# A change to a kernel

A Trainium2 kernel in raw Bass. Each change is traced through the code before it is run; then its result is given, and at the end why.

## The inputs

From the reference program:

~~~python
kernel_name = 'mk_seq_postln_d1_jaxref_r8_bbe017'
_drawn_inputs = setup_inputs
def setup_inputs(seed: int=0):
    np.random.seed(seed)
    _w = jnp.asarray
    def _L0_attn_setup():
        import jax, jax.numpy as jnp
        import numpy as np
        B, L, D_IN, D_OUT, H = (4, 256, 128, 128, 16)
        DH = D_OUT // H
        EPS = 1e-06
        def _rmsnorm(x, w):
            var = jnp.mean(jnp.square(x), axis=-1, keepdims=True)
            return x * jax.lax.rsqrt(var + EPS) * w
        key = jax.random.key(seed)
        ks = jax.random.split(key, 12)
        s_in = 1.0 / np.sqrt(D_IN)
        s_out = 1.0 / np.sqrt(D_OUT)
        return {'x': jax.random.normal(ks[0], (B, L, D_IN), jnp.float32), 'Wq': jax.random.normal(ks[1], (D_OUT, D_IN), jnp.float32) * s_in, 'Wk': jax.random.normal(ks[2], (D_OUT, D_IN), jnp.float32) * s_in, 'Wv': jax.random.normal(ks[3], (D_OUT, D_IN), jnp.float32) * s_in, 'Wg': jax.random.normal(ks[4], (D_OUT, D_IN), jnp.float32) * s_in, 'Wb': jax.random.normal(ks[5], (D_OUT, D_IN), jnp.float32) * s_in, 'Wa': jax.random.normal(ks[6], (H, D_IN), jnp.float32) * s_in, 'dt_bias': jnp.ones((H,), jnp.float32), 'A_log': jnp.log(jax.random.uniform(ks[7], (H,), jnp.float32, 0.001, 16.0)), 'norm_w': jnp.ones((DH,), jnp.float32), 'Wo': jax.random.normal(ks[8], (D_OUT, D_OUT), jnp.float32) * s_out, 'bo': jnp.zeros((D_OUT,), jnp.float32)}
    _L0_attn_in = _L0_attn_setup()
    def _L0_ffn_setup():
        import jax, jax.numpy as jnp
        import numpy as np
        S, B, H, I, E = (64, 2, 128, 352, 8)
        key = jax.random.key(seed)
        ks = jax.random.split(key, 5)
        return {'hidden_states': jax.random.normal(ks[0], (S, B, H), dtype=jnp.float32), 'router_w': jax.random.normal(ks[1], (E, H), dtype=jnp.float32) * 0.02, 'gate_w': jax.random.normal(ks[2], (E, I, H), dtype=jnp.float32) * 0.02, 'up_w': jax.random.normal(ks[3], (E, I, H), dtype=jnp.float32) * 0.02, 'down_w': jax.random.normal(ks[4], (E, H, I), dtype=jnp.float32) * 0.02}
    _L0_ffn_in = _L0_ffn_setup()
    _d = {'L0_attn_x': _L0_attn_in['x'], 'L0_attn_Wq': _L0_attn_in['Wq'], 'L0_attn_Wk': _L0_attn_in['Wk'], 'L0_attn_Wv': _L0_attn_in['Wv'], 'L0_attn_Wg': _L0_attn_in['Wg'], 'L0_attn_Wb': _L0_attn_in['Wb'], 'L0_attn_Wa': _L0_attn_in['Wa'], 'L0_attn_dt_bias': _L0_attn_in['dt_bias'], 'L0_attn_A_log': _L0_attn_in['A_log'], 'L0_attn_norm_w': _L0_attn_in['norm_w'], 'L0_attn_Wo': _L0_attn_in['Wo'], 'L0_attn_bo': _L0_attn_in['bo'], 'L0_ffn_router_w': _L0_ffn_in['router_w'], 'L0_ffn_gate_w': _L0_ffn_in['gate_w'], 'L0_ffn_up_w': _L0_ffn_in['up_w'], 'L0_ffn_down_w': _L0_ffn_in['down_w']}
    _x0 = _d['L0_attn_x']
    _d['L0_attn_x'] = jax.random.normal(jax.random.fold_in(jax.random.key(seed), 1), (16, 512, 128), dtype=_x0.dtype)
    del _x0
    return _d
def setup_inputs(seed=0):
    import zlib
    import numpy as np
    out = dict(_drawn_inputs(seed))
    spreads = {'L0_attn_dt_bias': (1.0, 0.6), 'L0_attn_norm_w': (1.0, 0.2), 'L0_attn_bo': (0.0, 0.1)}
    factors = {'L0_ffn_router_w': 6.232,
     'L0_ffn_gate_w': 5.903,
     'L0_ffn_up_w': 5.862,
     'L0_ffn_down_w': 5.863}
    for name, (base, spread) in spreads.items():
        noise = np.random.default_rng([zlib.crc32(name.encode()), seed]).standard_normal(out[name].shape)
        drawn = base * np.exp(spread * noise) if base else spread * noise
        out[name] = jnp.asarray(drawn.astype(out[name].dtype))
    for name, factor in factors.items():
        out[name] = (out[name] * factor).astype(out[name].dtype)
    return out
~~~

## The kernel

This version passes the check below. Parts that the changes do not touch are left out, as marked.

~~~python
from contextlib import ExitStack
import concourse.bass as bass
from concourse import mybir
F32 = mybir.dt.float32
I32 = mybir.dt.int32
ALU = mybir.AluOpType
ACT = mybir.ActivationFunctionType
AX = mybir.AxisListType.X
P = 128
NB, L, D = 16, 512, 128
H, DH = 16, 8
T, C = 32, 4
NW, NCH = L // T, T // C
WN = NB * T
NN = NB * NCH
TW = WN // P
NT = NW * TW
E, I = 8, 352
# ... lines 19 to 23 left out
HAS_PRE = (True, True, True, False, False)
HAS_CHAIN = (False, True, True, True, False)
HAS_POST = (False, False, True, True, True)
class Win:
    def __init__(self, i, par):
        self.i, self.par = i, par
# ... lines 30 to 32 left out
    def shift(self, n):
# ... lines 34 to 50 left out
def kind_of(win, first, last):
    return FIRST if first else LAST if last else FULL
def block_kernel(nc, t):
    ctx = ExitStack()
    with ctx:
        def sb(name, shape, dt=F32):
            return ctx.enter_context(nc.sbuf_tensor(name, shape, dt))
        def sem(name):
            return ctx.enter_context(nc.semaphore(name))
        def two(name, shape):
            return [sb(f"{name}{n}", shape) for n in range(2)]
        w_proj = sb("w_proj", [P, 6, D])
        w_a = sb("w_a", [P, H])
        w_o = sb("w_o", [P, D])
        w_r = sb("w_r", [P, E])
        ident = sb("ident", [P, P])
        heads = sb("heads", [P, P])
        heads_q = sb("heads_q", [P, P])
        heads_mean = sb("heads_mean", [P, P])
        below = sb("below", [P, P])
        ones = sb("ones", [P, P])
        bias_o = sb("bias_o", [1, D])
        iota_e = sb("iota_e", [P, E])
        iota_t = sb("iota_t", [1, MT])
        neg_a = sb("neg_a", [P, 1])
        norm_w = sb("norm_w", [P, 1])
        dt_row = sb("dt_row", [1, P])
# ... lines 78 to 84 stand in the diff
        stats = sb("stats", [P, TW, 6])
# ... lines 86 to 91 stand in the diff
            return att.enter_context(nc.sbuf_tensor(name, shape, F32))
        def two_a(name, shape):
            return [sa(f"{name}{n}", shape) for n in range(2)]
        x_ct = two_a("x_ct", [P, WN])
        x_tc = sa("x_tc", [P, TW * D])
        k_rep = two_a("k_rep", [P, DH, WN])
        q_rep = two_a("q_rep", [P, DH, WN])
        beta_v = two_a("beta_v", [P, WN])
        beta_gam = two_a("beta_gam", [P, WN])
        gam = two_a("gam", [P, WN])
        to_end = two_a("to_end", [P, C, NN])
        akk = two_a("akk", [P, 9, NN])
        aqk = two_a("aqk", [P, 10, NN])
        delta = two_a("delta", [P, C, NN])
        gate_in = sa("gate_in", [P, WN])
        gate = two_a("gate", [P, WN])
        zbg_r = sa("zbg_r", [P, 3, WN])
        zbg_a = sa("zbg_a", [P, 3, WN])
        alpha, beta, g_sig = (zbg_a[:, n, :] for n in range(3))
        spare = zbg_r[:, :, :].rearrange("p a (b n) -> p (a b) n", n=NN)
        kk, beta_near, beta_far = spare[:, 0:6, :], spare[:, 6:9, :], spare[:, 9:12, :]
        kq_s, kq_sq = sa("kq_s", [P, 2, WN]), sa("kq_sq", [P, 2, WN])
        k_s, q_s, q_scaled = kq_s[:, 0, :], kq_s[:, 1, :], kq_sq[:, 1, :]
        far = sa("far", [P, 3, NN])
        qk = sa("qk", [P, 10, NN])
        S = [sa(f"S{n}", [P, NB, DH]) for n in range(NS)]
# ... lines 118 to 123 left out
        y_prod = qk
# ... lines 125 to 129 left out
        psum = ctx.enter_context(nc.psum_tensor("banks", [P, 8, WN], F32))
        pb = [psum[:, n, :] for n in range(8)]
        zbg_ps, kq_ps = psum[:, 0:3, :], psum[:, 3:5, :]
        y_ps, post_ps = pb[5:7], pb[7]
        s_const = sem("s_const")
        s_setup = sem("s_setup")
        s_zero = sem("s_zero")
        s_xct = [sem(f"s_xct{n}") for n in range(2)]
        s_xtc = [sem(f"s_xtc{n}") for n in range(2)]
        s_kout, s_qout = sem("s_kout"), sem("s_qout")
        s_krep, s_qrep = ([sem(f"s_{n}rep{m}") for m in range(2)] for n in "kq")
        act, dve, pool, pe = (Steps(sem(f"s_{n}")) for n in ("act", "dve", "pool", "pe"))
        att.close()
        U = 4
        gate_we = sb("gate_we", [P, E, I])
        up_we = sb("up_we", [P, E, I])
        down_we = sb("down_we", [P, IC, E, D])
        top = sb("top", [P, NT])
        cand = sb("cand", [P, NT, E])
        one_hot = sb("one_hot", [P, NT, E])
        total = sb("total", [P, NT, E])
        before = sb("before", [P, NT, E])
# ... lines 152 to 158 stand in the diff
        expert_f = sb("expert_f", [1, MT])
        expert_at = sb("expert_at", [1, MT], I32)
        xs = [sb(f"xs{n}", [P, D]) for n in range(U)]
        ys = [sb(f"ys{n}", [P, D]) for n in range(U)]
        xs_t = two("xs_t", [P, P])
        silu = two("silu", [P, I])
        hid = two("hid", [P, IC * P])
        hid_t = two("hid_t", [P, IC, P])
        back_y = two("back_y", [P, TW, D])
        res_y = two("res_y", [P, TW, D])
        out_y = two("out_y", [P, TW, D])
        s_wexp = sem("s_wexp")
        s_route, s_count, s_pad = sem("s_route"), sem("s_count"), sem("s_pad")
        s_sorted, s_back = sem("s_sorted"), [sem(f"s_back{n}") for n in range(2)]
        s_xs, s_ys = ([sem(f"s_{m}{n}") for n in range(U)] for m in ("xs", "ys"))
        s_xturn, s_xt, s_up, s_silu, s_hid, s_hturn, s_ht, s_down, s_y = (
            sem(f"s_{n}") for n in ("xturn", "xt", "up", "silu", "hid", "hturn", "ht", "down", "y"))
        s_pad2, s_stat = sem("s_pad2"), sem("s_stat")
        s_sum, s_var, s_rstd, s_norm = (sem(f"s_{n}") for n in ("sum", "var", "rstd", "norm"))
        s_out = [sem(f"s_out{n}") for n in range(2)]
        turn_ps, hturn_ps, down_ps = pb[0], pb[1], pb[2]
# ... lines 180 to 186 stand in the diff
            def link(ins):
                nonlocal n
                n += 1
                ins.then_inc(s_route, 1)
                eng.wait_ge(s_route, n)
            def over_t(x):
                return x.unsqueeze(2).to_broadcast([P, NT, E])
            def over_e(x):
                return x.unsqueeze(1).to_broadcast([P, NT, E])
            link(v.tensor_reduce(top[:, :], logits[:, :, :], AX, ALU.max))
            link(v.tensor_tensor(cand[:, :, :], logits[:, :, :], over_t(top[:, :]), ALU.is_equal))
            link(v.scalar_tensor_tensor(cand[:, :, :], cand[:, :, :], -float(E), over_e(iota_e[:, :]), ALU.mult, ALU.add))
            link(v.tensor_reduce(top[:, :], cand[:, :, :], AX, ALU.min))
            link(v.tensor_tensor(one_hot[:, :, :], cand[:, :, :], over_t(top[:, :]), ALU.is_equal))
            eng.wait_ge(s_count, 2)
            link(v.tensor_copy(total[:, :, :].rearrange("p t e -> p (t e)"), pb[1][:, 0:NT * E]))
            for e in range(E):
                link(v.tensor_tensor_scan(before[:, :, e], ones[:, 0:NT], total[:, :, e], 0.0, ALU.mult, ALU.add))
            link(v.tensor_scalar(tiles_f[:, :], before[:, NT - 1, :], float(P - 1), None, ALU.add))
# ... lines 206 to 208 left out
            link(v.tensor_tensor_scan(tile_end[:, :], ones[:, 0:E], tiles_f[:, :], 0.0, ALU.mult, ALU.add))
            link(v.tensor_tensor(tiles_f[:, :], tile_end[:, :], tiles_f[:, :], ALU.subtract))
            link(v.tensor_scalar(tiles_f[:, :], tiles_f[:, :], float(P), None, ALU.mult))
# ... lines 212 to 214 left out
            link(v.tensor_tensor(before[:, :, :], before[:, :, :], one_hot[:, :, :], ALU.mult))
# ... lines 216 to 266 left out
        def finish_pe(eng):
# ... lines 268 to 272 left out
            mm(pb[1][:, 0:NT * E], ones[:, :], hot, start=True, stop=True).then_inc(s_count, 1)
# ... lines 274 to 288 left out
            def h_turn(i, u):
# ... lines 290 to 292 left out
                for c in range(IC):
                    last = tr(hturn_ps[:, c * P:(c + 1) * P], hid[par][:, c * P:(c + 1) * P], ident[:, :])
                last.then_inc(s_hturn, 1)
            def down(i, u):
# ... lines 297 to 300 left out
                for c in range(IC):
                    last = mm(down_ps[:, 0:D], hid_t[par][:, c, :],
                              down_we[:, c, :, :].rearrange("p e d -> p (e d)")[:, bass.ds(at, D)],
                              start=(c == 0), stop=(c == IC - 1))
                last.then_inc(s_down, 1)
# ... lines 306 to 316 left out
        def finish_act(eng):
            attention_done(eng)
            A = nc.scalar.activation
            def x_copy(i, u):
# ... lines 321 to 323 left out
                A(xs_t[par][:, :], turn_ps[:, 0:P], ACT.Copy).then_inc(s_xt, 1)
            def silu_of(i, u):
# ... lines 326 to 328 left out
                A(silu[par][:, :], g_ps[par][:, 0:I], ACT.Silu).then_inc(s_silu, 1)
            def h_copy(i, u):
# ... lines 331 to 333 left out
                A(hid_t[par][:, :, :].rearrange("p c n -> p (c n)"), hturn_ps[:, 0:IC * P], ACT.Copy).then_inc(s_ht, 1)
# ... lines 335 to 344 left out
            def norm(i, par):
                w = i * 2 + par
                eng.wait_ge(s_var, TW * (w + 1))
                A(rstd[:, :], mv[:, :, 1], ACT.Ln, bias=ln_eps[:, 0:1]).then_inc(s_rstd, 1)
                eng.wait_ge(s_rstd, 2 * w + 1)
                A(rstd[:, :], rstd[:, :], ACT.Exp, scale=-0.5).then_inc(s_rstd, 1)
# ... lines 351 to 367 left out
        def finish_dve(eng):
# ... lines 369 to 374 left out
            def hidden(i, u):
# ... lines 376 to 379 left out
                v.tensor_tensor(hid[par][:, 0:I], u_ps[par][:, 0:I], silu[par][:, :], ALU.mult).then_inc(s_hid, 1)
# ... lines 381 to 391 left out
            def norm(i, par):
# ... lines 393 to 397 left out
                for k in range(TW):
                    v.bn_stats(stats[:, k, :], res_y[par][:, k, :]).then_inc(s_stat, 1)
                eng.wait_ge(s_stat, TW * (w + 1))
                v.tensor_copy(settle[:, :], ones[:, 0:1])
                for k in range(TW):
                    v.bn_aggr(mv[:, k, :], stats[:, k, :]).then_inc(s_var, 1)
                eng.wait_ge(s_rstd, 2 * w + 2)
                at_least(eng, s_out[par], 16 * i)
                for k in range(TW):
                    v.tensor_scalar(out_y[par][:, k, :], res_y[par][:, k, :], mv[:, k, 0:1], rstd[:, k:k + 1],
                                    ALU.subtract, ALU.mult).then_inc(s_norm, 1)
                eng.wait_ge(s_norm, TW * (w + 1))
            token_windows(eng, norm)
        block = ctx.enter_context(nc.Block())
        def slots(tile):
            return tile.rearrange("p (n j) -> p j n", j=C)
# ... lines 414 to 423 left out
        class Body:
# ... lines 425 to 429 left out
            def step(self, label, ins):
                if self.dry:
                    self.steps.order[self.kind].append(label)
                else:
                    assert self.steps.order[self.kind][self.at] == label
                    ins().then_inc(self.steps.sem, 1)
                self.at += 1
            def wait(self, steps, label, back=0):
                if self.dry:
                    return
                kind, body = self.kind, self.win.w
                if back:
                    n = body if isinstance(body, int) else None
                    if n is None:
                        kind = FULL
                    else:
                        m = n - back
                        kind = PRE_ONLY if m == -1 else FIRST if m == 0 else LAST if m == NW - 1 else FULL
                        if m < -1:
                            return
                if label not in steps.order[kind]:
                    return
                self.eng.wait_ge(steps.sem, steps.value(label, kind, body - back))
# ... lines 453 to 458 left out
            def own(self):
                if self.dry or not self.at:
                    return
                label = self.steps.order[self.kind][self.at - 1]
                self.eng.wait_ge(self.steps.sem, self.steps.value(label, self.kind, self.win.w))
# ... lines 464 to 469 left out
        def pe_body(b):
            w = b.win
            pre, chain, post = HAS_PRE[b.kind], HAS_CHAIN[b.kind], HAS_POST[b.kind]
            nxt, prv = w.shift(1), w.shift(-1)
            mm, tr = nc.tensor.matmul, nc.tensor.transpose
            def project(label, n, out, bias=False):
                def go():
                    if bias:
                        mm(out, dt_row[:, :], ones[0:1, :].unsqueeze(1).to_broadcast([1, TW, P]), start=True, stop=False)
                    return mm(out, w_proj[:, n, :], x_ct[nxt.par][:, :], start=not bias, stop=True)
                b.step(label, go)
            def head_sum(label, src, out, ready, by=heads):
                b.wait(*ready)
                b.step(label, lambda: mm(out[:, 0:src.shape[1]], by[:, :], src, start=True, stop=True))
# ... lines 484 to 495 left out
            def y_deltas():
                b.wait(pool, "y_prod3")
# ... lines 498 to 506 left out
            def soft_sum(n, label):
                if n == 0:
                    b.wait(act, "zbg_ln")
                if n == 2:
                    b.wait(act, "gate_g")
                def go():
                    mm(zbg_ps[:, n, :], ident[:, :], zbg_r[:, n, :], start=True, stop=False)
                    return mm(zbg_ps[:, n, :], ident[:, :], zbg_a[:, n, :], start=False, stop=True)
                b.step(label, go)
            def y_mean():
                b.wait(act, "y_sq")
                b.wait(act, "logits", back=1)
                b.step("ms", lambda: mm(post_ps, heads_mean[:, :], y_sq[:, :], start=True, stop=True))
            def out_proj():
# ... lines 521 to 524 left out
                b.wait(pool, "ctx")
                def go():
                    mm(post_ps, ones[0:1, :], bias_o[0:1, :].unsqueeze(1).to_broadcast([1, TW, D]), start=False, stop=False, skip_group_check=True)
                    for i in range(TW):
                        last = mm(post_ps[:, i * D:(i + 1) * D], ctx_t[:, i * P:(i + 1) * P], w_o[:, :],
                                  start=False, stop=True, skip_group_check=True)
                    return last
                b.step("attn", go)
            def turn():
                b.wait(act, f"x1_{TW - 1}")
                def go():
                    for i in range(TW):
                        last = tr(post_ps[:, i * P:(i + 1) * P], x1[:, i, :], ident[:, :])
                    return last
                b.step("turn", go)
            def router():
                b.wait(act, "x1_ct")
                def go():
                    for i in range(TW):
                        last = mm(post_ps[:, i * E:(i + 1) * E], x1_ct[:, i, :], w_r[:, :], start=True, stop=True)
                    return last
                b.step("router", go)
            qkf = qk[:, :, :].rearrange("p s n -> p (s n)")
            kkf = kk.rearrange("p s n -> p (s n)")
# ... lines 549 to 562 stand in the diff
                b.wait(act, "kq_s")
                head_sum("nk", kq_sq[:, 0, :], kq_ps[:, 0, :], (act, "kq_sq"))
                head_sum("nq", kq_sq[:, 1, :], kq_ps[:, 1, :], (act, "kq_sq"), heads_q)
            if post:
                y_chunks(3, prv, back=1)
            if pre:
                soft_sum(0, "z_sum")
                soft_sum(1, "b_sum")
                soft_sum(2, "g_sum")
                b.wait(act, "alpha")
                project("v", 2, zbg_ps[:, 0, :])
            if post:
                y_deltas()
                y_mean()
            if chain:
                y_chunks(0, w)
            if post:
                out_proj()
# ... lines 581 to 596 stand in the diff
        def act_body(b):
            w = b.win
            pre, post = HAS_PRE[b.kind], HAS_POST[b.kind]
            nxt, prv = w.shift(1), w.shift(-1)
# ... lines 601 to 626 stand in the diff
                b.step("alpha", lambda: A(alpha, zbg_ps[:, 0, :], ACT.Exp, scale=neg_a[:, 0:1]))
                b.wait(pe, "b_sum")
                b.step("beta", lambda: A(beta, zbg_ps[:, 1, :], ACT.Exp, scale=-1.0))
                b.wait(pe, "g_sum")
                b.step("g_sig", lambda: A(g_sig, zbg_ps[:, 2, :], ACT.Exp, scale=-1.0))
                b.link("S", NCH - 1, back=1)
                b.wait(act, "alpha")
                b.step("gam0", lambda: A(slots(gam[nxt.par])[:, 0, :], slots(alpha)[:, 0, :], ACT.Copy))
                b.step("to_end2", lambda: A(to_end[nxt.par][:, 2, :], slots(alpha)[:, 3, :], ACT.Copy))
            if post:
                b.wait(pe, "y")
                b.wait(dve, "y_n", back=1)
                b.wait(pe, "router", back=1)
                b.step("y_sq", lambda: A(y_sq[:, :], y_ps[prv.par], ACT.Square))
                b.wait(pe, "ms")
                b.step("rms", lambda: A(y_sq[:, :], post_ps, ACT.Ln, bias=rms_eps[:, 0:1]))
                b.own()
                b.step("rms_r", lambda: A(y_sq[:, :], y_sq[:, :], ACT.Exp, scale=-0.5))
            if pre:
# ... lines 646 to 658 stand in the diff
                for i in range(TW):
                    b.step(f"x1_{i}", lambda: A(x1[:, i, :], post_ps[:, i * D:(i + 1) * D], ACT.Identity,
                                                bias=shift[:, i:i + 1], scale=rstd[:, i:i + 1]))
                b.wait(dve, "y_n")
                at = prv.w * TW
                b.own()
# ... lines 665 to 673 stand in the diff
                                           post_ps[:, 0:TW * E].rearrange("p (i e) -> p i e", i=TW), ACT.Copy))
        def pool_body(b):
            w = b.win
            pre, chain, post = HAS_PRE[b.kind], HAS_CHAIN[b.kind], HAS_POST[b.kind]
            nxt, prv = w.shift(1), w.shift(-1)
            tt = nc.gpsimd.tensor_tensor
            def mul(label, out, x, y, op=ALU.mult):
                b.step(label, lambda: tt(out, x, y, op))
            def q_times_s(c):
                if c == 0:
                    if not b.dry:
                        b.dma(s_qrep, w)
                    b.link("S", NCH - 1, back=1)
                else:
                    b.link("S", c - 1)
                if c % 2 == 0:
                    last, back = (("y0", 1), ("y3", 0), ("y2", 0), ("y1", 0))[c // 2]
                    b.wait(pe, last, back)
                s = S[c % NS][:, :, :].rearrange("p b d -> p d b").unsqueeze(2).to_broadcast([P, DH, C, NB])
                mul(f"q_prod{c}", q_prod[c // 2][:, :, c % 2, :, :], s, rep_chunk(q_rep[w.par], c, "d j b"))
            if post:
                b.link("sub2", NCH - 1, back=1)
                b.wait(pe, "qk_far", back=1)
                dl, aq, at = delta[prv.par], aqk[prv.par], 0
                for d in range(C):
                    mul(f"y_prod{d}", y_prod[:, at:at + C - d, :], aq[:, at:at + C - d, :], dl[:, 0:C - d, :])
                    at += C - d
            if chain:
                q_times_s(0)
                q_times_s(1)
            if pre:
                b.wait(act, "kq_r")
                mul("kq_n", kq_s[:, :, :], kq_s[:, :, :], kq_sq[:, :, :])
            if chain:
                q_times_s(2)
            if pre:
                al, bt = slots(alpha), slots(beta)
                gm = slots(gam[nxt.par])
                b.wait(act, "gam0")
                mul("far0", far[:, 0:2, :], al[:, 2:4, :], al[:, 1:3, :])
                mul("gam1", gm[:, 1, :], al[:, 0, :], al[:, 1, :])
                b.own()
                mul("far2", far[:, 2, :], far[:, 1, :], al[:, 1, :])
                mul("gam2", gm[:, 2, :], gm[:, 1, :], al[:, 2, :])
                b.own()
# ... lines 719 to 732 stand in the diff
                mul("kk_far2", kk[:, 5, :], kn[:, 3, :], kn[:, 0, :])
                b.wait(act, "beta")
                mul("beta_near", beta_near, bt[:, 1:4, :], al[:, 1:4, :])
                mul("beta_far", beta_far[:, 0:2, :], bt[:, 2:4, :], far[:, 0:2, :])
                mul("beta_far2", beta_far[:, 2, :], bt[:, 3, :], far[:, 2, :])
# ... lines 738 to 757 stand in the diff
                b.wait(act, "g_sig")
                b.wait(pool, "ctx")
                mul("pre_end", gate[nxt.par][:, :], gate_in[:, :], g_sig)
            if chain:
                q_times_s(7)
        def dve_body(b):
            w = b.win
            pre, chain, post = HAS_PRE[b.kind], HAS_CHAIN[b.kind], HAS_POST[b.kind]
# ... lines 766 to 771 stand in the diff
                s_in, s_out = S[c % NS][:, bs, :], S[(c + 1) % NS][:, bs, :]
                up, ks_h, tri_h, de = upd[:, bs, :, :], ks[:, :, bs], tri[:, :, bs], d_end[:, :, bs]
                n = C * HB * DH
                at = h * HB * DH * (C + 1)
                flat = upd[:, :, :, :].rearrange("p b d s -> p (b d s)")[:, at:at + n]
                prod = flat.rearrange("p (j b d) -> p j b d", j=C, b=HB)
                def rep(order):
                    return k_rep[w.par][:, :, :].rearrange("p d (b c j) -> p c d b j", c=NCH, j=C)[:, c, :, bs, :] \
                        .rearrange(f"p d b j -> p {order}")
                yield "k_prod", lambda: v.tensor_tensor(
                    prod, s_in.unsqueeze(1).to_broadcast([P, C, HB, DH]), rep("j b d"), ALU.mult)
                yield "k_sum", lambda: v.tensor_reduce(ks_h, prod, AX, ALU.add)
                yield "decay", lambda: v.tensor_tensor(
                    up[:, :, :, C], s_in,
                    chunk_jb(gam[w.par][:, :], c)[:, C - 1, bs].unsqueeze(2).to_broadcast([P, HB, DH]), ALU.mult)
                yield "k_gam", lambda: v.tensor_tensor(ks_h, ks_h, chunk_jb(beta_gam[w.par][:, :], c)[:, :, bs], ALU.mult)
                yield "rhs", lambda: v.tensor_tensor(dl, chunk_jb(beta_v[w.par][:, :], c)[:, :, bs], ks_h, ALU.subtract)
                for s in range(C - 1):
                    m = C - 1 - s
                    a = slot_chunk(akk[w.par], c)[:, s:s + C * (m - 1) + 1:C, bs]
                    yield f"tri{s}", lambda: v.tensor_tensor(
                        tri_h[:, 0:m, :], a, dl[:, s:s + 1, :].to_broadcast([P, m, HB]), ALU.mult)
                    yield f"sub{s}", lambda: v.tensor_tensor(dl[:, s + 1:C, :], dl[:, s + 1:C, :], tri_h[:, 0:m, :], ALU.subtract)
                yield "d_end", lambda: v.tensor_tensor(de, dl, slot_chunk(to_end[w.par], c)[:, :, bs], ALU.mult)
                yield "upd", lambda: v.tensor_tensor(
                    up[:, :, :, 0:C], rep("b d j"),
                    de.rearrange("p j b -> p b j").unsqueeze(2).to_broadcast([P, HB, DH, C]), ALU.mult)
                yield "S", lambda: v.tensor_reduce(s_out, up, AX, ALU.add)
            def chunk(c):
                if c == 0:
                    if not b.dry:
                        b.dma(s_krep, w)
                    b.wait(pool, "beta_gam", back=1)
                    b.wait(act, "to_end0", back=1)
                    b.wait(pool, "y_prod3", back=1)
                    b.wait(dve, "akk_far", back=1)
                    b.wait(dve, "beta_v", back=1)
                before, done = w.w * NCH + c, w.w * NCH + c + 1
                if not isinstance(before, int) and not b.dry:
                    before, done = b.eng.to_reg(before), b.eng.to_reg(done)
                for k, pair in enumerate(zip(half_chunk(c, 0), half_chunk(c, 1))):
                    for h, (name, ins) in enumerate(pair):
                        assert name == links[k]
                        if name == "S":
                            b.wait(pool, f"q_prod{(c + 1 - NS) % NCH}", back=0 if c + 1 >= NS else 1)
                        if b.dry:
                            continue
                        if k:
                            b.eng.wait_ge(s_link[links[k - 1], h], done)
                        elif not isinstance(before, int) or before > 0:
                            b.eng.wait_ge(s_link["S", h], before)
                        ins().then_inc(s_link[name, h], 1)
            if chain:
                chunk(0)
                chunk(1)
                chunk(2)
                chunk(3)
            if pre:
                b.wait(act, "beta")
                b.wait(pe, "v")
                b.link("rhs", NCH - 1, back=1)
                b.step("beta_v", lambda: v.tensor_tensor(beta_v[nxt.par][:, :], zbg_ps[:, 0, :], beta, ALU.mult))
            if post:
                b.wait(act, "rms_r")
                b.wait(pe, "y")
                b.wait(act, "x1_keep", back=1)
                b.wait(pe, "turn", back=1)
                b.step("y_n", lambda: v.tensor_tensor(y_n, y_ps[prv.par], y_sq[:, :], ALU.mult))
            if chain:
                chunk(4)
            if post:
                b.wait(pe, "attn")
# ... lines 844 to 856 stand in the diff
                b.step("akk_near", lambda: v.tensor_tensor(ak[:, 0:3, :], near, beta_near, ALU.mult))
# ... lines 858 to 876 stand in the diff
            w = b.win
            pre, chain, post = HAS_PRE[b.kind], HAS_CHAIN[b.kind], HAS_POST[b.kind]
            nxt, prv, far2 = w.shift(1), w.shift(-1), w.shift(2)
            e = b.eng
            if chain:
                if not (isinstance(w.w, int) and w.w + 2 >= NW):
                    b.wait(pe, "v", back=1)
                    e.dma_start(x_ct[w.par][:, :], t["x_ct"][:, bass.ds(far2.w, 1), :].rearrange("p o n -> p (o n)")) \
                        .then_inc(s_xct[w.par], 16)
            if pre:
                if not (isinstance(w.w, int) and w.w <= 0):
                    b.dma(s_krep, prv)
                    b.dma(s_qrep, prv)
                b.wait(pool, "kq_n")
                e.dma_start(t["k_dram"][nxt.par], k_s).then_inc(s_kout, 16)
                b.wait(pool, "q_gam")
                e.dma_start(t["q_dram"][nxt.par], q_scaled).then_inc(s_qout, 16)
                for name, dst, s_out, s_rep in (("k_dram", k_rep, s_kout, s_krep), ("q_dram", q_rep, s_qout, s_qrep)):
                    b.dma1(s_out, nxt)
                    src = t[name][nxt.par].rearrange("(h d) n -> h (d n)", d=DH).unsqueeze(1).to_broadcast([H, DH, DH * WN])
                    e.dma_start(dst[nxt.par][:, :, :].rearrange("p d n -> p (d n)"), src).then_inc(s_rep[nxt.par], 16)
            if chain:
                b.wait(pe, "res")
                e.dma_start(x_tc[:, :], t["x_tc"][bass.ds(w.w, 1), :, :].rearrange("o p n -> (o p) n")) \
                    .then_inc(s_xtc[w.par], 16)
        def windows(steps, eng, body, setup):
            def run(kind, win):
                body(Body(steps, eng, kind, win, False))
            setup(eng)
            run(PRE_ONLY, Win(-1, 1))
            run(FIRST, Win(0, 0))
            run(FULL, Win(0, 1))
            with eng.Fori(1, NW // 2 - 1) as i:
                run(FULL, Win(i, 0))
                run(FULL, Win(i, 1))
            run(FULL, Win(NW // 2 - 1, 0))
            run(LAST, Win(NW // 2 - 1, 1))
            run(POST_ONLY, Win(NW // 2, 0))
        for steps, body in ((pe, pe_body), (act, act_body), (pool, pool_body), (dve, dve_body)):
# ... lines 916 to 922 stand in the diff
                     iota_e=iota_e[:, :], iota_t=iota_t[:, :])
        @block.sync
        def _(eng):
            def setup(e):
                for name, src in t["consts"].items():
                    e.dma_start(tiles[name], src).then_inc(s_const, 16)
                for n in range(2):
                    e.dma_start(x_ct[n][:, :], t["x_ct"][:, n, :]).then_inc(s_xct[n], 16)
                e.dma_start(dt_in[:, :], t["dt_bias"].rearrange("(o h) -> o h", o=1)).then_inc(s_const, 16)
                e.dma_start(neg_a[:, :], t["A_log"].rearrange("(h o) -> h o", o=1).unsqueeze(1).to_broadcast([H, DH, 1])).then_inc(s_const, 16)
                e.dma_start(norm_w[:, :], t["norm_w"].rearrange("(d o) -> d o", o=1).unsqueeze(0).to_broadcast([H, DH, 1])).then_inc(s_const, 16)
                e.dma_start(bias_o[:, :], t["bo"].rearrange("(o n) -> o n", o=1)).then_inc(s_const, 16)
                e.wait_ge(s_setup, n_setup)
                e.dma_start(t["x_sorted"].rearrange("(m p) d -> p m d", p=P),
                            zero[:, :].unsqueeze(1).to_broadcast([P, MT, D])).then_inc(s_pad, 16)
            windows(Steps(None), eng, sp_body, setup)
            finish_sync(eng)
        @block.tensor
        def _(eng):
            def setup(e):
                e.wait_ge(s_const, n_const)
                e.wait_ge(s_setup, n_setup)
# ... lines 945 to 947 left out
        def _(eng):
            def setup(e):
                e.wait_ge(s_const, n_const)
                e.wait_ge(s_setup, n_setup)
                nc.scalar.preload_act_table_set("natural_log_exp_and_others")
                nc.scalar.activation(neg_a[:, :], neg_a[:, :], ACT.Exp).then_inc(s_zero, 1)
                e.wait_ge(s_zero, 1)
                nc.scalar.mul(neg_a[:, :], neg_a[:, :], -1.0).then_inc(s_zero, 1)
                e.wait_ge(s_zero, 2)
            windows(act, eng, act_body, setup)
            finish_act(eng)
        @block.gpsimd
        def _(eng):
            def setup(e):
                e.wait_ge(s_setup, n_setup)
            windows(pool, eng, pool_body, setup)
            finish_pool(eng)
        @block.vector
        def _(eng):
            def setup(e):
                nc.vector.memset(S[0][:, :, :], 0.0).then_inc(s_setup, 1)
                for n in range(2):
                    nc.vector.memset(to_end[n][:, C - 1, :], 1.0).then_inc(s_setup, 1)
                nc.vector.memset(zero[:, :], 0.0).then_inc(s_setup, 1)
# ... lines 972 to 978 stand in the diff
                                            ALU.mult).then_inc(s_setup, 1)
                e.wait_ge(s_setup, n_setup)
            windows(dve, eng, dve_body, setup)
            finish_dve(eng)
def kernel(**inputs):
    import numpy as _np
    import concourse.bacc as _bacc
    from concourse import mybir as _mybir
    from concourse.bass_utils import run_bass_kernel_spmd as _run
    a = {k: _np.ascontiguousarray(v) for k, v in inputs.items()}
    f = _np.float32
    x = a["L0_attn_x"]
    chan = _np.arange(P)
    same_head = (chan[:, None] // DH == chan[None, :] // DH).astype(f)
    down = _np.zeros((E, IC * P, D), a["L0_ffn_down_w"].dtype)
    down[:, :I, :] = a["L0_ffn_down_w"].transpose(0, 2, 1)
    arrays = {
        "x_ct": x.reshape(NB, NW, T, D).transpose(3, 1, 0, 2).reshape(D, NW, WN),
# ... lines 997 to 1005 left out
        "below": (chan[:, None] < chan[None, :]).astype(f), "ones": _np.ones((P, P), f),
# ... lines 1007 to 1012 left out
    names = ("w_q", "w_k", "w_v", "w_g", "w_b", "w_a", "w_o", "w_r", "ident", "heads", "heads_q", "heads_mean", "below", "ones",
# ... lines 1014 to 1024 left out
~~~

## The check

Each version is built for the chip and then run in the instruction-level simulator with its race detector on. The run must end, and the outputs must be finite and agree with the reference within bounds. A version can fail by a data race, a semaphore race, a deadlock, NaN or inf, wrong values, a read of memory that it has not written, or a refusal by the build. The simulator fills memory that was never written with NaN and refuses most reads of bytes that still belong to an earlier tile. The race detector takes semaphore waits and drains, with what follows from them, as order. Queue order serves between TensorE's matmuls and transposes, except in the row-tile case below; on another engine it does not order a compute instruction's write after an earlier compute instruction's read, whatever the distance. It also counts as data races, when nothing orders them, two engines on one PSUM bank and 32-partition quadrant, reads included; two matmuls from different row tiles of one tiling mode into one bank and quadrant; and two Pool instructions in which different Q7 cores both read or both write the same 16 partitions, the cores being counted from each operand's start partition. A wait on an engine's compute instruction covers its earlier compute instructions. Most reads of SBUF or PSUM bytes last written under another tensor's name are refused, padding included.

## Change 1, to the kernel above

~~~diff
--- before.py
+++ after.py
@@ -78,7 +78,6 @@
         dt_in = sb("dt_in", [1, H])
         rms_eps = sb("rms_eps", [P, 1])
         ln_eps = sb("ln_eps", [P, 1])
-        minus_one = sb("minus_one", [P, TW])
         zero = sb("zero", [P, D])
         x1_all = sb("x1_all", [P, NT, D])
         logits = sb("logits", [P, NT, E])
@@ -86,6 +85,7 @@
         mv = sb("mv", [P, TW, 2])
         rstd = sb("rstd", [P, TW])
         shift = sb("shift", [P, TW])
+        settle = sb("settle", [P, 1])
         att = ExitStack()
         att.__enter__()
         def sa(name, shape):
@@ -152,7 +152,6 @@
         tiles_i = sb("tiles_i", [P, E], I32)
         tiles_f = sb("tiles_f", [P, E])
         tile_end = sb("tile_end", [P, E])
-        settle = sb("settle", [P, 1])
         place_f = sb("place_f", [P, NT])
         place = sb("place", [P, NT], I32)
         past = sb("past", [1, MT, E])
@@ -180,7 +179,7 @@
         g_ps, u_ps = pb[3:5], pb[5:7]
         n_route = 0
         def attention_done(eng):
-            for st, last in ((pe, "router"), (act, "logits"), (pool, "ln_shift"), (dve, f"mv{TW - 1}")):
+            for st, last in ((pe, "router"), (act, "logits"), (pool, "ctx"), (dve, "ln_shift")):
                 eng.wait_ge(st.sem, st.value(last, POST_ONLY, NW))
         def route(eng):
             v, n = nc.vector, 0
@@ -549,14 +548,14 @@
             if pre:
                 if not b.dry:
                     b.dma(s_xct, nxt)
-                b.wait(dve, "akk_far", back=1)
-                project("k", 1, kq_ps[:, 0, :])
-                project("q", 0, kq_ps[:, 1, :])
                 b.wait(dve, "aqk_far", back=1)
                 b.wait(act, "aqk_same", back=1)
                 project("z", 5, zbg_ps[:, 0, :], True)
                 project("b", 4, zbg_ps[:, 1, :])
                 project("g", 3, zbg_ps[:, 2, :])
+                b.wait(dve, "akk_far", back=1)
+                project("k", 1, kq_ps[:, 0, :])
+                project("q", 0, kq_ps[:, 1, :])
             if post:
                 y_chunks(2, prv, back=1)
             if pre:
@@ -581,16 +580,16 @@
             if chain:
                 y_chunks(1, w)
             if pre:
-                b.wait(act, "kq_ln")
-                head_sum("kk_near", kkf[:, 0:3 * NN], kq_ps[:, 0, :], (pool, "kk_near"))
-                head_sum("kk_far", kkf[:, 3 * NN:6 * NN], kq_ps[:, 1, :], (pool, "kk_far2"))
-            if pre:
                 b.wait(act, "g_sig")
                 b.wait(dve, "beta_v")
                 head_sum("qk_same", qkf[:, 0:4 * NN], zbg_ps[:, 0, :], (pool, "qk_same"))
                 head_sum("qk_near", qkf[:, 4 * NN:7 * NN], zbg_ps[:, 1, :], (pool, "qk_near"))
             if pre:
                 head_sum("qk_far", qkf[:, 7 * NN:10 * NN], zbg_ps[:, 2, :], (pool, "qk_far2"))
+            if pre:
+                b.wait(act, "kq_ln")
+                head_sum("kk_near", kkf[:, 0:3 * NN], kq_ps[:, 0, :], (pool, "kk_near"))
+                head_sum("kk_far", kkf[:, 3 * NN:6 * NN], kq_ps[:, 1, :], (pool, "kk_far2"))
             if post:
                 turn()
                 router()
@@ -601,26 +600,26 @@
             A = nc.scalar.activation
             if pre:
                 b.wait(pool, "pre_end", back=1)
-                b.wait(dve, "aqk_far", back=1)
+                b.wait(dve, "akk_far", back=1)
                 b.wait(pe, "qk_far", back=1)
                 b.wait(act, "to_end2", back=1)
                 if not b.dry and not (isinstance(w.w, int) and w.w < 0):
                     b.dma1(s_kout, w)
                     b.dma1(s_qout, w)
+                b.wait(pe, "g")
+                b.step("zbg_relu", lambda: A(zbg_r[:, :, :], zbg_ps, ACT.Relu, scale=-1.0))
+                b.step("zbg_abs", lambda: A(zbg_a[:, :, :], zbg_ps, ACT.Abs))
                 b.wait(pe, "q")
                 b.step("kq_sq", lambda: A(kq_sq[:, :, :], kq_ps, ACT.Square))
                 b.step("kq_s", lambda: A(kq_s[:, :, :], kq_ps, ACT.Copy))
-                b.wait(pe, "g")
-                b.step("zbg_relu", lambda: A(zbg_r[:, :, :], zbg_ps, ACT.Relu, scale=-1.0))
-                b.step("zbg_abs", lambda: A(zbg_a[:, :, :], zbg_ps, ACT.Abs))
+                b.wait(act, "zbg_abs")
+                b.step("zbg_exp", lambda: A(zbg_a[:, :, :], zbg_a[:, :, :], ACT.Exp, scale=-1.0))
+                b.own()
+                b.step("zbg_ln", lambda: A(zbg_a[:, :, :], zbg_a[:, :, :], ACT.Ln, bias=1.0))
                 b.wait(pe, "nq")
                 b.step("kq_ln", lambda: A(kq_sq[:, :, :], kq_ps, ACT.Ln))
                 b.own()
                 b.step("kq_r", lambda: A(kq_sq[:, :, :], kq_sq[:, :, :], ACT.Exp, scale=-0.5))
-                b.wait(act, "zbg_abs")
-                b.step("zbg_exp", lambda: A(zbg_a[:, :, :], zbg_a[:, :, :], ACT.Exp, scale=-1.0))
-                b.own()
-                b.step("zbg_ln", lambda: A(zbg_a[:, :, :], zbg_a[:, :, :], ACT.Ln, bias=1.0))
                 b.step("gate_g", lambda: A(gate_in[:, :], zbg_ps[:, 2, :], ACT.Copy, scale=norm_w[:, 0:1]))
             if pre:
                 b.wait(pe, "z_sum")
@@ -646,13 +645,16 @@
                 b.wait(pool, "far2")
                 b.step("to_end1", lambda: A(to_end[nxt.par][:, 1, :], far[:, 1, :], ACT.Copy))
                 b.step("to_end0", lambda: A(to_end[nxt.par][:, 0, :], far[:, 2, :], ACT.Copy))
+            if pre:
+                b.wait(pe, "qk_same")
+                b.step("aqk_same", lambda: A(aqk[nxt.par][:, 0:4, :].rearrange("p s n -> p (s n)"), zbg_ps[:, 0, :], ACT.Copy))
             if post:
                 b.wait(dve, f"mv{TW - 1}")
                 b.wait(act, f"x1_{TW - 1}", back=1)
                 b.step("ln_ln", lambda: A(rstd[:, :], mv[:, :, 1], ACT.Ln, bias=ln_eps[:, 0:1]))
                 b.own()
                 b.step("ln_r", lambda: A(rstd[:, :], rstd[:, :], ACT.Exp, scale=-0.5))
-                b.wait(pool, "ln_shift")
+                b.wait(dve, "ln_shift")
                 b.wait(pool, "ctx")
                 b.wait(pe, "turn", back=1)
                 b.wait(act, "x1_keep", back=1)
@@ -665,9 +667,6 @@
                 b.step("x1_keep", lambda: A(x1_all[:, bass.ds(at, TW), :], x1[:, :, :], ACT.Copy))
                 b.wait(pe, "turn")
                 b.step("x1_ct", lambda: A(x1_ct, post_ps.rearrange("p (i n) -> p i n", i=TW), ACT.Copy))
-            if pre:
-                b.wait(pe, "qk_same")
-                b.step("aqk_same", lambda: A(aqk[nxt.par][:, 0:4, :].rearrange("p s n -> p (s n)"), zbg_ps[:, 0, :], ACT.Copy))
             if post:
                 b.wait(pe, "router")
                 b.step("logits", lambda: A(logits[:, bass.ds(at, TW), :],
@@ -719,14 +718,20 @@
                 mul("gam3", gm[:, 3, :], gm[:, 2, :], al[:, 3, :])
                 b.own()
                 mul("q_gam", q_scaled, q_s, gam[nxt.par][:, :])
+                kn, qn = slots(k_s), slots(q_s)
+                b.wait(pe, "y")
+                mul("qk_same", qk[:, 0:4, :], qn, kn)
             if post:
                 b.wait(dve, "y_n")
                 b.wait(pe, "attn", back=1)
                 mul("ctx", slots(ctx_t[:, :]), y_n.rearrange("p (j n) -> p j n", j=C), slots(gate[prv.par][:, :]))
+            if pre:
+                mul("qk_near", qk[:, 4:7, :], qn[:, 1:4, :], kn[:, 0:3, :])
+                mul("qk_far", qk[:, 7:9, :], qn[:, 2:4, :], kn[:, 0:2, :])
+                mul("qk_far2", qk[:, 9, :], qn[:, 3, :], kn[:, 0, :])
             if chain:
                 q_times_s(3)
             if pre:
-                kn, qn = slots(k_s), slots(q_s)
                 b.wait(pe, "g_sum")
                 mul("kk_near", kk[:, 0:3, :], kn[:, 1:4, :], kn[:, 0:3, :])
                 mul("kk_far", kk[:, 3:5, :], kn[:, 2:4, :], kn[:, 0:2, :])
@@ -738,20 +743,9 @@
             if chain:
                 q_times_s(4)
             if pre:
-                b.wait(pe, "y")
-                mul("qk_same", qk[:, 0:4, :], qn, kn)
-                mul("qk_near", qk[:, 4:7, :], qn[:, 1:4, :], kn[:, 0:3, :])
-                mul("qk_far", qk[:, 7:9, :], qn[:, 2:4, :], kn[:, 0:2, :])
-                mul("qk_far2", qk[:, 9, :], qn[:, 3, :], kn[:, 0, :])
                 mul("beta_gam", beta_gam[nxt.par][:, :], beta, gam[nxt.par][:, :])
             if chain:
                 q_times_s(5)
-            if post:
-                b.wait(act, "ln_r")
-                b.wait(act, f"x1_{TW - 1}", back=1)
-                mul("ln_mean", shift[:, :], mv[:, :, 0], rstd[:, :])
-                b.own()
-                mul("ln_shift", shift[:, :], shift[:, :], minus_one[:, :])
             if chain:
                 q_times_s(6)
             if pre:
@@ -766,6 +760,8 @@
             nxt, prv = w.shift(1), w.shift(-1)
             v = nc.vector
             HB = NB // 2
+            def r3(bank):
+                return bank[:, 0:3 * NN].rearrange("p (s n) -> p s n", s=3)
             def half_chunk(c, h):
                 bs = slice(h * HB, (h + 1) * HB)
                 kr, dl = k_rep[w.par], slot_chunk(delta[w.par], c)[:, :, bs]
@@ -844,13 +840,27 @@
                 b.wait(act, "ln_ln", back=1)
                 for i in range(TW):
                     b.step(f"stats{i}", lambda: v.bn_stats(stats[:, i, :], post_ps[:, i * D:(i + 1) * D]))
-            if chain:
-                b.wait(dve, f"stats{TW - 1}")
+                b.own()
+                b.step("settle", lambda: v.tensor_copy(settle[:, :], ones[:, 0:1]))
+                for i in range(TW):
+                    b.step(f"mv{i}", lambda: v.bn_aggr(mv[:, i, :], stats[:, i, :]))
+            if chain:
                 chunk(5)
-            if pre:
-                ak, aq = akk[nxt.par], aqk[nxt.par]
-                def r3(bank):
-                    return bank[:, 0:3 * NN].rearrange("p (s n) -> p s n", s=3)
+            if post:
+                b.wait(act, "ln_r")
+                b.wait(act, f"x1_{TW - 1}", back=1)
+                b.step("ln_shift", lambda: v.scalar_tensor_tensor(shift[:, :], mv[:, :, 0], -1.0, rstd[:, :], ALU.mult, ALU.mult))
+            if pre:
+                aq = aqk[nxt.par]
+                b.wait(pe, "qk_near")
+                b.wait(pool, "y_prod3")
+                b.step("aqk_near", lambda: v.tensor_tensor(aq[:, 4:7, :], r3(zbg_ps[:, 1, :]), slots(alpha)[:, 1:4, :], ALU.mult))
+                b.wait(pe, "qk_far")
+                b.step("aqk_far", lambda: v.tensor_tensor(aq[:, 7:10, :], r3(zbg_ps[:, 2, :]), far[:, :, :], ALU.mult))
+            if chain:
+                chunk(6)
+            if pre:
+                ak = akk[nxt.par]
                 near, away = r3(kq_ps[:, 0, :]), r3(kq_ps[:, 1, :])
                 b.wait(pe, "kk_near")
                 b.wait(pool, "beta_far2")
@@ -858,19 +868,6 @@
                 b.wait(pe, "kk_far")
                 b.step("akk_far2", lambda: v.tensor_tensor(ak[:, 8, :], away[:, 2, :], beta_far[:, 2, :], ALU.mult))
                 b.step("akk_far", lambda: v.tensor_tensor(ak[:, 4:6, :], away[:, 0:2, :], beta_far[:, 0:2, :], ALU.mult))
-            if post:
-                if not chain:
-                    b.own()
-                for i in range(TW):
-                    b.step(f"mv{i}", lambda: v.bn_aggr(mv[:, i, :], stats[:, i, :]))
-            if chain:
-                chunk(6)
-            if pre:
-                b.wait(pe, "qk_near")
-                b.wait(pool, "y_prod3")
-                b.step("aqk_near", lambda: v.tensor_tensor(aq[:, 4:7, :], r3(zbg_ps[:, 1, :]), slots(alpha)[:, 1:4, :], ALU.mult))
-                b.wait(pe, "qk_far")
-                b.step("aqk_far", lambda: v.tensor_tensor(aq[:, 7:10, :], r3(zbg_ps[:, 2, :]), far[:, :, :], ALU.mult))
             if chain:
                 chunk(7)
         def sp_body(b):
@@ -916,7 +913,7 @@
             for kind in range(5):
                 body(Body(steps, None, kind, Win(0, 0), True))
         n_const = 16 * (len(t["consts"]) + 4)
-        n_setup = 9
+        n_setup = 8
         tiles = dict(w_q=w_proj[:, 0, :], w_k=w_proj[:, 1, :], w_v=w_proj[:, 2, :], w_g=w_proj[:, 3, :],
                      w_b=w_proj[:, 4, :], w_a=w_a[:, :], w_o=w_o[:, :], w_r=w_r[:, :], ident=ident[:, :],
                      heads=heads[:, :], heads_q=heads_q[:, :], heads_mean=heads_mean[:, :], below=below[:, :], ones=ones[:, :],
@@ -972,7 +969,6 @@
                 nc.vector.memset(rms_eps[:, :], RMS_EPS).then_inc(s_setup, 1)
                 e.wait_ge(s_const, n_const)
                 nc.vector.memset(ln_eps[:, :], LN_EPS).then_inc(s_setup, 1)
-                nc.vector.memset(minus_one[:, :], -1.0).then_inc(s_setup, 1)
                 for row, src in ((w_proj[:, 5, :], w_a[:, :]), (dt_row[:, :], dt_in[:, :])):
                     nc.vector.tensor_scalar(row.rearrange("p (h d) -> p h d", d=DH),
                                             src.unsqueeze(2).to_broadcast([src.shape[0], H, DH]), -1.0, None,
~~~

### Trace

1. The diff, in order.
   - `minus_one` goes; `settle` [P,1] moves ahead of `att`.
   - `attention_done` awaits Pool `ctx` and DVE `ln_shift`.
   - PE projects z, b, g (banks 0-2) before k, q (banks 3, 4), and does the qk head sums before the kk ones.
   - ACT: top wait becomes `akk_far`; zbg steps precede the kq ones; `aqk_same` moves before `ln_ln`; `ln_shift` is awaited on DVE.
   - Pool: the four qk products move around `ctx`; `ln_mean`/`ln_shift` go.
   - DVE: `settle` and `mv` follow stats; `ln_shift` is new; aqk precedes `chunk(6)`, akk follows it.
   - `n_setup` is 8 and the `minus_one` memset goes.

2. Setup count. Increments: S[0] 1, `to_end` 2, `zero` 1, `rms_eps` 1, `ln_eps` 1, the two rows 2. The sum is 8, equal to `n_setup`. No printed use of `minus_one` remains. `settle` is 4 bytes per partition against 16 removed, so space does not grow materially. It is written by DVE only.

3. End labels. POST_ONLY on Pool gives `y_prod0..3`, `ctx`; on DVE `y_n`, `stats0..3`, `settle`, `mv0..3`, `ln_shift`. TW = 512/128 = 4, so both named labels exist and are last. The final phase's `settle` write follows the DVE's own earlier ones once `attention_done` is passed; the head of `finish_dve` is among the left-out lines.

4. Do `stats` and `mv` race? `b.own()` after `stats3` waits for that step before `settle`, so every `bn_aggr` reads finished stats. Next window's `bn_stats` overwrites bytes that `mv3` read: `b.wait(act, "ln_ln", back=1)` precedes it, and `ln_ln` itself waited on `mv3`. The next `mv0` write against the previous `ln_shift` read of `mv` on DVE needs more than queue order; the `own()` on the new `stats3` covers all earlier DVE steps, `ln_shift` included. Both directions are ordered.

5. `ln_shift` operands: `mv[:, :, 0]`, `rstd` and `shift` are all [128,4] fp32 in SBUF. The operation gives (mean * -1) * rstd, the former value. `b.wait(act, "ln_r")` orders `rstd`, and through `ln_ln` also `mv3`. The old readers of `shift` finish by `x1_3` back=1. The next `ln_ln` write of `rstd` waits on the next `mv3`, issued after the `own()` that covers `ln_shift`. ACT x1 waits for DVE `ln_shift`. Nothing is left open on `shift`.

6. PSUM banks 0-2. Before z of the next window PE waits for `aqk_far` (banks 1 and 2 read, and the earlier `beta_v`) and `aqk_same` (bank 0, after `g_sig`). Then `akk_far` back=1 precedes k and q in banks 3, 4; it is the last of the three akk steps. ACT reads banks 0-2 for relu and abs while PE may write 3 and 4: different banks. `qk_same` waits for `g_sig` and `beta_v`; `kk_near` waits for `kq_ln`. During the aqk reads ACT holds bank 0, DVE bank 1 and PE writes bank 2, so no pair meets.

7. ACT's top waits only for PE `qk_far` back=1, yet `kk_far` now comes after it and reads `kk`, which lies inside `zbg_r`. Can `zbg_relu` overwrite `kk` under the matmul? The new `b.wait(dve, "akk_far", back=1)` follows `b.wait(pe, "kk_far")` on DVE. The current `g` wait also covers PE's earlier instructions. The same `akk_far` wait covers the reads of alpha and `far` by the aqk steps and of `beta_near`/`beta_far` by the akk steps. The overwrite cannot be early.

8. ACT's own chain: abs, wait on abs, exp, `own`, ln, then `nq`, `kq_ln`, `own`, `kq_r`. `kq_sq` was finished before PE's `nq`. `gate_g` still precedes `g_sum` on PE. Before `x1_keep`, `own()` still names `x1_3`, since `aqk_same` left from after it and is earlier now.

9. Pool's `qk` doubles as `y_prod`. For window 1 (FULL): `y_prod0..3` written after PE `qk_far` back=1; then `q_prod0..2`, far and gam; `b.wait(pe, "y")`, behind which stands PE's `y_prod3` wait; then `qk_same`. Both the read by PE and the write by Pool are over. For window 0 (FIRST) neither `y` nor `y_prod` exists: what guards `qk` against the PRE_ONLY matmuls? ACT's top waits on `qk_far` back=1, and Pool waits on ACT's `kq_r` and `gam0`; the guard follows transitively. Middle trips repeat window 1. LAST has no pre block, and its `y_prod` awaits `qk_far` of the preceding FULL body.

10. Inputs of the early products: `kn` and `qn` come from in-place `kq_n`. `own()` on `gam3` before `q_gam` covers it. `q_gam` writes `q_scaled`, another buffer than `q_s`. `kn`/`qn` are assigned in Python under `pre` before every later use, also under `pre`.

11. The aqk and akk writes. `aqk[nxt.par]` has the parity Pool's `y_prod` reads as `prv`. DVE waits for `y_prod3` directly; ACT's `aqk_same` waits for PE `qk_same`, hence Pool `qk_same`, hence the earlier `y_prod3`. `far` is ready because `qk_near` and `qk_far2` follow `far2` on Pool. `akk[nxt.par]` was read by chunks of window w-1, whose S links are awaited by chunk 0 onward. Chunk 0 of the next window waits for `akk_far`, now later but still before `chunk(7)`.

12. Is there a cycle? Pool's early `y` wait: PE `y` needs `v`, the soft sums, ACT `alpha` and earlier q products, none behind Pool's `qk_same`; `ctx` already needed `y_n`, which needs `y`. ACT `aqk_same` needs PE through y1 and `attn`, so Pool up to `ctx` and `q_prod3` and DVE up to `y_n`; none needs `ln_ln`. DVE `ln_shift` after `chunk(5)` needs `ln_r`, which needs `aqk_same` and `mv3`, all earlier. `chunk(6)` may wait for a q product; Pool reaches `q_prod5` without any akk step and no longer waits for `ln_r`. `q_prod6` needs y1, which precedes PE's qk sums. PE's `turn` awaits `x1_3`, which needs `ln_shift` and no PE step after `kk_far`. The graph is acyclic.

13. The aliases of x1, y_n, y_sq, x1_ct and the q products are partly in left-out lines; their printed waits (`y_n`, `ctx`, `turn`, `router`, `x1_keep`, y0..y3) are retained. The waits removed from Pool guarded `mv`, `rstd` and `shift` only, as far as the printed lines show.

14. Weighing: no certain fault and no possible one stands. The riskiest new access is ACT's overwrite of `zbg_r` while the later-placed `kk_far` could be reading it; it is closed by `b.wait(dve, "akk_far", back=1)`. The forecast is that the version passes.

Verdict before the run: it passes the check (chance of passing: 90 in 100).

### Result

The version passed the check.

## Why change 1 passed

A near version failed with a data race:

~~~text
RaceCondition: Single-core race (core 0)
WRITE(zbg_r) without proper synchronization with prior op READ(zbg_r) which is DVE instruction #12, but this WRITE is only synchronized with DVE instructions through #11.
Prior Instruction I-3701 : DVE TensorTensor wait:S[s_pool]>=17 out=[dt.float32@akk0_set:[[1152, 128], [1, 384]]] in=[dt.float32@banks_set+1536:[[4096, 128], [1, 384]], dt.float32@zbg_r_set+768:[[1536, 128], [1, 384]]] op=AluOpType.mult  update:S[s_dve]++1
Current Instruction I-1985 : ACT Activation wait:S[s_pe]>=19 out=[dt.float32@zbg_r_set:[[1536, 128], [1, 1536]]] in=[dt.float32@banks_set:[[4096, 128], [1, 1536]], 0, -1, 0] func=ActivationFunctionType.Relu  update:S[s_act]++1
~~~

From that version to this one:

~~~diff
--- before.py
+++ after.py
@@ -601,5 +601,5 @@
             if pre:
                 b.wait(pool, "pre_end", back=1)
-                b.wait(dve, "aqk_far", back=1)
+                b.wait(dve, "akk_far", back=1)
                 b.wait(pe, "qk_far", back=1)
                 b.wait(act, "to_end2", back=1)
~~~

The weak point is `zbg_relu`, which overwrites all of `zbg_r`. That tensor also holds `kk`, read by PE's kk head sums, and `beta_near` and `beta_far`, read by the akk steps. The change makes `akk_far` the last DVE step of the pre block, and makes PE project z, b and g before its own `b.wait(dve, "akk_far", back=1)`. ACT's `b.wait(pe, "g")` therefore no longer carries the akk reads. The line that does is `b.wait(dve, "akk_far", back=1)` at ACT's top.

The near version kept `aqk_far` there. Its message names a DVE TensorTensor into `akk0` reading `zbg_r_set+768`. `beta_near` starts at slot 6, and 6 × 128 = 768, so this is `akk_near` of PRE_ONLY. Eight setup instructions, `beta_v`, `aqk_near` and `aqk_far` make 11; `akk_near` is #12, and the write was synchronized only through #11. The write is the Relu with `s_pe>=19`: 16 PRE_ONLY steps plus z, b and g of FIRST. With the wait on `akk_far`, DVE is covered through all three akk steps.

The rule is the check's and the message's: a write needs a wait that covers the earlier read on another engine. In the kernel before the change, `aqk_far` came after the akk steps on DVE, so the old wait covered them.

The trace in hindsight. The forecast was right. Step 7 decided it: it says the `akk_far` wait covers the reads of `beta_near`/`beta_far` by the akk steps, which is the pair the near version raced on. Step 14 puts the risk on PE's `kk_far` read of `kk`; that read is also covered by `b.wait(pe, "g")`, as step 7 notes, so the wait alone decides only the DVE reads. Steps 3, 9, 12 and 13 rest partly on left-out lines: the head of `finish_dve`, the PE label `y`, the labels y0 to y3, `NS`, and the aliases of x1, y_n, y_sq and the q products. The pass settles these for the simulated run; the chip was not run.

To carry over. When steps are reordered on one engine, recheck each wait elsewhere that named the formerly last step, and check it against every alias of the overwritten buffer; here `beta_near` and `beta_far` live inside `zbg_r`.
